# Decoder stack with self, cross and causal attention and expert layers

A Trainium2 kernel in raw Bass, and a series of changes to it. Each change is traced through the code, then its result is given.

The kernel runs a decoder over B = 4 batches of S = 256 tokens, as a series of blocks in which every engine has its own stream and semaphores order the engines within a block. In `wide_attention` the tensor engine loops over the batches and, inside each, over PAIRS = 8 head pairs; output projections, and in self-attention the query and key projections, go through the PSUM bank `misc`, value projections and scores through the four banks of `ring`, and attention outputs through `obank`. The scalar engine evacuates `misc`, except for the output projection, and takes the exponentials, the vector engine takes maxima, normalises, writes `oT` and reads the output projection, and `xT` is refilled for each batch by the sync engine (self-attention) or by Pool (cross-attention). The causal block follows the same plan with NG = 4 groups of four heads, Pool copying each batch into `kTb`, `qTb` and `vb`. `misc_done` and `out_done` count finished groups of matmuls into `misc`, and the waits on them are multiples of the batch index plus an offset.

## The inputs

The reference program's inputs, by name, type and shape:

~~~text
x: float32 [4, 256, 128]
ctx_1024: float32 [4, 256, 128]
L0_attn_Wq: float32 [128, 1024]
L0_attn_bq: float32 [1024]
L0_attn_Wk: float32 [128, 1024]
L0_attn_bk: float32 [1024]
L0_attn_Wv: float32 [128, 1024]
L0_attn_bv: float32 [1024]
L0_attn_Wo: float32 [1024, 128]
L0_attn_bo: float32 [128]
L0_xattn_Wq: float32 [128, 1024]
L0_xattn_Wkv: float32 [128, 2048]
L0_xattn_Wo: float32 [1024, 128]
L0_xattn_null_kv: float32 [2, 64]
L0_xattn_q_scale: float32 [64]
L0_xattn_k_scale: float32 [64]
L0_xattn_ln_in_g: float32 [128]
L0_xattn_ln_in_b: float32 [128]
L0_xattn_ln_ctx_g: float32 [128]
L0_xattn_ln_ctx_b: float32 [128]
L0_xattn_ln_out_g: float32 [128]
L0_xattn_ln_out_b: float32 [128]
L0_ffn_ln1_g: float32 [128]
L0_ffn_ln1_b: float32 [128]
L0_ffn_ln2_g: float32 [128]
L0_ffn_ln2_b: float32 [128]
L0_ffn_Wq: float32 [128, 128]
L0_ffn_bq: float32 [128]
L0_ffn_Wk: float32 [128, 128]
L0_ffn_bk: float32 [128]
L0_ffn_Wv: float32 [128, 128]
L0_ffn_bv: float32 [128]
L0_ffn_Wp: float32 [128, 128]
L0_ffn_bp: float32 [128]
L0_ffn_gate_W: float32 [128, 8]
L0_ffn_gate_b: float32 [8]
L0_ffn_exp_W1: float32 [8, 128, 512]
L0_ffn_exp_b1: float32 [8, 512]
L0_ffn_exp_W2: float32 [8, 512, 128]
L0_ffn_exp_b2: float32 [8, 128]
L1_attn_Wq: float32 [128, 128]
L1_attn_bq: float32 [128]
L1_attn_Wk: float32 [128, 128]
L1_attn_bk: float32 [128]
L1_attn_Wv: float32 [128, 128]
L1_attn_bv: float32 [128]
L1_ffn_w1_w: float32 [512, 128]
L1_ffn_w1_s: float32 [512]
L1_ffn_w2_w: float32 [512, 128]
L1_ffn_w2_s: float32 [512]
L1_ffn_h1_w: float32 [512, 512]
L1_ffn_h1_s: float32 [512]
L1_ffn_h2_w: float32 [512, 512]
L1_ffn_h2_s: float32 [512]
L1_ffn_w3_w: float32 [128, 512]
L1_ffn_w3_s: float32 [128]
~~~

## The kernel

This version passes the check below. Parts that the changes do not touch are left out, as marked.

~~~python
from contextlib import ExitStack
import concourse.bass as bass
from concourse import mybir
F32 = mybir.dt.float32
BF16 = mybir.dt.bfloat16
I32 = mybir.dt.int32
U32 = mybir.dt.uint32
ALU = mybir.AluOpType
ACT = mybir.ActivationFunctionType
AX = mybir.AxisListType
B, S, D = 4, 256, 128
P = 128
NC = B * S // P
CB = S // P
H, A = 16, 64
PAIRS = H // 2
HD = D // H
E, FF = 8, 4 * D
FC = FF // P
LN_EPS = 1e-5
NORM_EPS = 1e-12
MASKED = 1e30
COLS = {}
# ... lines 24 to 28 left out
NCOLS = sum(w for _, w in COLS.values())
ROWS = {}
# ... lines 31 to 33 left out
NROWS = sum(w for _, w in ROWS.values())
# ... lines 35 to 37 left out
    def done(self, ins):
        self.n += 1
        ins.then_inc(self.sem, 1)
# ... lines 41 to 43 left out
def decoder(nc, t, upto=99):
    ctx = ExitStack()
    with ctx:
        wide = ctx.enter_context(ExitStack())
        scope = [ctx]
        def sb(name, shape, dt=F32):
            return scope[0].enter_context(nc.sbuf_tensor(name, shape, dt))
        def sem(name):
            return ctx.enter_context(nc.semaphore(name))
# ... lines 53 to 58 left out
        CONSTS = [-0.5, LN_EPS, float(A) ** 0.5, -float(A) ** 0.5]
# ... lines 60 to 110 left out
        with nc.Block() as block:
            @block.sync
            def _(sp):
                sp.dma_start(cols[:, :], t["cols"]).then_inc(loadA, 16)
                sp.dma_start(A_wv[:, :], t["A_wv"]).then_inc(loadAw, 16)
                sp.dma_start(A_wk[:, :], t["A_wk"]).then_inc(loadAw, 16)
                sp.dma_start(x_res[:, :, :], t["x"].rearrange("(j p) d -> p j d", p=P)).then_inc(loadA, 16)
                sp.dma_start(B_wkv[:, :], t["B_wkv"]).then_inc(loadB, 16)
                sp.dma_start(B_wo[:, :, :], t["B_wo"].rearrange("(a p) d -> p a d", p=P)).then_inc(loadB, 16)
            @block.scalar
            def _(act):
                act.dma_start(A_wq[:, :], t["A_wq"]).then_inc(loadAw, 16)
                act.dma_start(A_wo[:, :, :], t["A_wo"].rearrange("(a p) d -> p a d", p=P)).then_inc(loadAw, 16)
                act.dma_start(rows[:, :], t["rows"].partition_broadcast(P)).then_inc(loadA, 16)
                act.dma_start(ctx_tok[:, :, :], t["ctx"].rearrange("(j p) d -> p j d", p=P)).then_inc(loadB, 16)
                act.dma_start(B_wq[:, :], t["B_wq"]).then_inc(loadB, 16)
            @block.gpsimd
            def _(pool):
                nc.gpsimd.memset(ident[:, :], 0.0).then_inc(cst, 1)
                pool.wait_ge(cst, 1)
                nc.gpsimd.affine_select(out=ident[:, :], in_=ident[:, :], compare_op=ALU.not_equal, fill=1.0,
                                        base=0, pattern=[[-1, P]], channel_multiplier=1).then_inc(cst, 1)
                nc.gpsimd.memset(ones[:, :], 1.0).then_inc(cst, 1)
                for k, value in enumerate(CONSTS):
                    nc.gpsimd.memset(const[:, k, :], value).then_inc(cst, 1)
            @block.vector
            def _(dve):
                for i in range(2):
                    nc.vector.memset(kz[i][:, :, :], 0.0)
                ch = Chain(dve, dch0)
                dve.wait_ge(loadA, 48)
                ch.done(nc.vector.tensor_scalar(cols[:, 0:PAIRS], cols[:, 0:PAIRS], -float(A) ** -0.5, None, ALU.mult))
                bo = row("A_bo").unsqueeze(1).broadcast_to([P, NC, D])
                ch.done(nc.vector.tensor_tensor(x_res[:, :, :], x_res[:, :, :], bo, ALU.add))
        U = CB * PAIRS
        TL = 3
        RING = 4
        ring = ctx.enter_context(nc.psum_tensor("ring", [P, RING, 512], F32))
        ptb = ctx.enter_context(nc.psum_tensor("ptb", [P, CB, 512], F32))
        obank = ctx.enter_context(nc.psum_tensor("obank", [P, 512], F32))
        misc = ctx.enter_context(nc.psum_tensor("misc", [P, 512], F32))
        def wide_attention(name, cross):
            xT_ready = sem(name + "_xT_ready")
            ring_done = sem(name + "_ring_done")
            ring_free = sem(name + "_ring_free")
            misc_done, misc_free = sem(name + "_misc_done"), sem(name + "_misc_free")
            max_ready, exp_done = sem(name + "_max_ready"), sem(name + "_exp_done")
            norm_done = sem(name + "_norm_done")
# ... lines 159 to 163 left out
            qsum_ready, ksum_ready, krn_ready = sem(name + "_qsum"), sem(name + "_ksum"), sem(name + "_krn")
            PRE = 3 * RING if cross else RING
            NR = PRE + U
            M0 = 1 if cross else 0
            NM = M0 + PAIRS + (2 if cross else 1)
            DSTEPS = 5 * PAIRS + 9 if cross else PAIRS + 2
            PSTEPS = 4 if cross else 1
            lnum = 2 if cross else 1
            wq, wo = (B_wq, B_wo) if cross else (A_wq, A_wo)
            with nc.Block() as block:
                @block.sync
                def _(sp):
                    if not cross:
                        with sp.Fori(0, B) as b:
                            sp.wait_ge(misc_done, NM * b)
                            sp.dma_start(xT[:, :], t["xT"][b]).then_inc(xT_ready, 16)
                @block.tensor
                def _(pe):
                    pe.sem_inc(pt_done, 4)
                    pe.sem_inc(o_done, 2)
                    pe.wait_ge(loadB if cross else loadAw, 64)
                    with pe.Fori(0, B) as b:
                        def ring_bank(r):
                            pe.wait_ge(ring_free, NR * b + r + 1)
                            return ring[:, r % RING, :]
                        def misc_bank(m):
                            pe.wait_ge(misc_free, NM * b + m + 1)
                            return misc
                        pe.wait_ge(xT_ready, 2 * b + 2 if cross else 16 * b + 16)
                        for r in range(2 * RING if cross else RING):
                            c, hf = r % RING // 2, r % 2
                            src = cT if cross else xT
                            w = (B_wkv[:, r // 4 * H * A + hf * 512:][:, 0:512]) if cross else A_wv[:, hf * 512:(hf + 1) * 512]
                            nc.tensor.matmul(ring_bank(r), src[:, c * P:(c + 1) * P], w, start=True, stop=True).then_inc(ring_done, 1)
                        if cross:
# ... lines 199 to 211 left out
                            for c in range(CB):
                                nullc = misc[:, 4 * PAIRS:8 * PAIRS].rearrange("p (a c h) -> p a c h", c=CB, h=2)[:, :, c, :]
                                ins = nc.tensor.matmul(nullc, xT[:, c * P:(c + 1) * P], wnull[:, :].rearrange("p (a h) -> p a h", h=2),
                                                       start=True, stop=True)
                            ins.then_inc(misc_done, 1)
                        for p in range(PAIRS + TL + 1):
                            if p < PAIRS:
                                misc_bank(M0 + p)
                                if cross:
                                    if p == 0:
# ... lines 222 to 224 left out
                                else:
                                    nc.tensor.matmul(misc[:, 0:S], wq[:, p * P:(p + 1) * P], xT[:, :], start=True, stop=True)
                                    ins = nc.tensor.matmul(misc[:, S:2 * S], A_wk[:, p * P:(p + 1) * P], xT[:, :], start=True, stop=True)
                                ins.then_inc(misc_done, 1)
                            if 1 <= p <= PAIRS:
                                pe.wait_ge(misc_free, NM * b + M0 + p + 1)
                                q = qT_all[:, p - 1, :] if cross else qT[(p - 1) % 2][:, :]
                                for c in range(CB):
# ... lines 233 to 254 left out
                        if cross:
                            misc_bank(M0 + PAIRS)
                            pe.wait_ge(pnt_ready, b + 1)
                            for c in range(CB):
                                ins = nc.tensor.transpose(misc[0:H, c * P:(c + 1) * P], pnt[:, c, :], ident[:, :])
                            ins.then_inc(misc_done, 1)
                        pe.wait_ge(o_free, PAIRS * b + PAIRS + 1)
                        misc_bank(NM - 1)
                        for c in range(CB):
                            for q in range(PAIRS):
                                ins = nc.tensor.matmul(misc[:, c * D:(c + 1) * D], oT[:, q, c * P:(c + 1) * P], wo[:, q, :],
                                                       start=q == 0, stop=q == PAIRS - 1 and not cross)
                            if cross:
                                ins = nc.tensor.matmul(misc[:, c * D:(c + 1) * D], pnT[:, c * P:(c + 1) * P], nvwo[:, :],
                                                       start=False, stop=True)
                        ins.then_inc(misc_done, 1)
                @block.scalar
                def _(act):
                    act.sem_inc(ring_free, RING)
                    act.sem_inc(misc_free, 1)
                    with act.Fori(0, B) as b:
                        act.wait_ge(o_done, PAIRS * b + 2)
                        for r in range(2 * RING if cross else RING):
                            c, hf = r % RING // 2, r % 2
                            dst = ktok if cross and r < RING else vtok
                            act.wait_ge(ring_done, NR * b + r + 1)
                            nc.scalar.copy(dst[:, c, hf * 512:(hf + 1) * 512], ring[:, r % RING, :]).then_inc(ring_free, 1)
                        if cross:
                            for r in range(2 * RING, PRE):
                                p = 2 * (r - 2 * RING)
                                act.wait_ge(ring_done, NR * b + r + 1)
                                src = ring[:, r % RING, :].rearrange("p (a s) -> p a s", a=2)
                                nc.scalar.activation(qsq[:, p:p + 2, :], src, ACT.Square)
                                nc.scalar.activation(qT_all[:, p:p + 2, :], src, ACT.Copy, scale=nqk[:, 0:1]).then_inc(ring_free, 1)
                            act.wait_ge(misc_done, NM * b + 1)
                            nc.scalar.copy(ssn[:, :], misc[:, 0:8 * PAIRS]).then_inc(misc_free, 1)
                        for p in range(PAIRS + 1):
                            if p < PAIRS:
                                act.wait_ge(misc_done, NM * b + M0 + p + 1)
                                if p >= 2:
                                    act.wait_ge(ring_done, NR * b + PRE + CB * (p - 1))
                                lo, hi = slice(0, A), slice(A, P)
                                if cross:
                                    nc.scalar.copy(kz[p % 2][lo, 0, :], misc[lo, 0:S])
                                    ins = nc.scalar.copy(kz[p % 2][hi, 1, :], misc[hi, 0:S])
                                else:
                                    nc.scalar.activation(qT[p % 2][:, :], misc[:, 0:S], ACT.Identity, bias=col("A_bq", p), scale=-float(A) ** -0.5)
                                    nc.scalar.activation(kz[p % 2][lo, 0, :], misc[lo, S:2 * S], ACT.Identity, bias=col("A_bk", p, 0, A))
                                    ins = nc.scalar.activation(kz[p % 2][hi, 1, :], misc[hi, S:2 * S], ACT.Identity, bias=col("A_bk", p, A, P))
                                ins.then_inc(misc_free, 1)
                            if 1 <= p:
                                q = p - 1
                                act.wait_ge(max_ready, PAIRS * b + q + 1)
                                act.wait_ge(pt_done, PAIRS * b + q + 1)
                                for c in range(CB):
                                    for h in range(2):
                                        if cross and c + h == 0:
                                            nc.scalar.activation(pn[:, q, :, :], pnarg[:, q, :, :], ACT.Exp)
                                        ins = nc.scalar.activation(
                                            probs[q % 4][:, c, h, :], ring[:, (PRE + CB * q + c) % RING, h * S:(h + 1) * S], ACT.Exp,
                                            bias=negmax[:, q, c, h:h + 1], scale=nrq[:, q, c, h:h + 1] if cross else -1.0,
                                            accum_out=sums[:, q, c, h:h + 1])
                                    ins.then_inc(ring_free, 1)
                        if cross:
                            act.wait_ge(misc_done, NM * b + M0 + PAIRS + 1)
                            nc.scalar.copy(pnT[:, :], misc[0:H, 0:S]).then_inc(misc_free, 1)
                @block.vector
                def _(dve):
                    dve.sem_inc(pt_free, 1)
                    dve.sem_inc(o_free, 1)
                    with dve.Fori(0, B) as b:
                        ch = Chain(dve, dve_steps, DSTEPS * b)
                        if cross:
                            k3 = ktok[:, :, :].rearrange("p c (h a) -> p (c h) a", a=A)
                            dve.wait_ge(ring_free, NR * b + RING + RING)
                            ch.step(nc.vector.tensor_tensor(ksq[:, :, :], k3, k3, ALU.mult))
                            ch.step(nc.vector.tensor_reduce(kss[:, :], ksq[:, :, :], AX.X, ALU.add))
                            nc.vector.tensor_scalar(kss[:, :], kss[:, :], NORM_EPS ** 2, None, ALU.max).then_inc(ksum_ready, 1)
                            dve.wait_ge(krn_ready, b + 1)
                            nc.vector.tensor_tensor(k3, k3, krn[:, :].unsqueeze(2).broadcast_to([P, CB * H, A]), ALU.mult).then_inc(khat_ready, 1)
                            dve.wait_ge(misc_free, NM * b + 2)
                            nc.vector.tensor_scalar(rqt[:, :], ssn[:, 0:4 * PAIRS], NORM_EPS ** 2, None, ALU.max).then_inc(qsum_ready, 1)
                            dve.wait_ge(rq_ready, b + 1)
                        for p in range(1, PAIRS + TL + 2):
                            if TL < p <= PAIRS + TL:
                                q = p - TL - 1
                                dve.wait_ge(o_done, PAIRS * b + q + 1)
                                dve.wait_ge(pt_done, PAIRS * b + q + 1 + 4)
                                nc.vector.tensor_copy(probsT[q % 2][:, :, :, :].rearrange("p h k (c q) -> p c (h k) q", c=CB),
                                                      ptb[:, :, :].rearrange("p c (k q) -> p c k q", q=P)).then_inc(pt_free, 1)
                            if TL + 2 <= p:
                                q = p - TL - 2
                                dve.wait_ge(o_done, PAIRS * b + q + 1 + 2)
                                if q == 0:
                                    dve.wait_ge(misc_done, NM * b)
                                if cross:
                                    nc.vector.tensor_copy(oT[:, q, :], obank[:, 0:S]).then_inc(o_free, 1)
                                else:
                                    nc.vector.tensor_scalar(oT[:, q, :], obank[:, 0:S], col("A_bv", q), None, ALU.add).then_inc(o_free, 1)
                            if 2 <= p <= PAIRS + 1:
                                q = p - 2
                                dve.wait_ge(ring_free, NR * b + PRE + CB * (q + 1) + RING)
                                if cross:
                                    ch.step(nc.vector.tensor_tensor(sums[:, q, :, :], sums[:, q, :, :], pn[:, q, :, :], ALU.add))
                                ch.step(nc.vector.reciprocal(rsum[:, q, :, :], sums[:, q, :, :]))
                                for c in range(CB):
                                    for h in range(2):
                                        pr = probs[q % 4][:, c, h, :]
                                        ins = nc.vector.tensor_scalar(pr, pr, rsum[:, q, c, h:h + 1], None, ALU.mult)
                                ins.then_inc(norm_done, 1)
                            if p <= PAIRS:
                                q = p - 1
                                dve.wait_ge(ring_done, NR * b + PRE + CB * (q + 1))
                                r = (PRE + CB * q) % RING
                                ins = nc.vector.tensor_reduce((mins if cross else negmax)[:, q, :, :],
                                                              ring[:, r:r + CB, :].rearrange("p c (h k) -> p c h k", h=2), AX.X, ALU.min)
                                if cross:
                                    ch.step(ins)
                                    ch.step(nc.vector.tensor_tensor(mins[:, q, :, :], mins[:, q, :, :], nulls(q), ALU.min))
                                    ch.step(nc.vector.tensor_tensor(negmax[:, q, :, :], mins[:, q, :, :], prq[:, q, :, :], ALU.mult))
                                    ins = nc.vector.tensor_tensor(pnarg[:, q, :, :], negmax[:, q, :, :], snr[:, q, :, :], ALU.add)
                                ins.then_inc(max_ready, 1)
                        if cross:
                            ins = nc.vector.tensor_tensor(pnt[:, :, :].rearrange("p c (a h) -> p a c h", h=2), pn[:, :, :, :], rsum[:, :, :, :], ALU.mult)
                            ins.then_inc(pnt_ready, 1)
                        dve.wait_ge(misc_done, NM * b + NM)
                        out = misc[:, 0:CB * D].rearrange("p (c d) -> p c d", c=CB)
                        xb = x_res[:, bass.ds(CB * b, CB), :]
                        if cross:
                            nc.vector.tensor_copy(y[:, :, :], out).then_inc(misc_free, 1)
                            dve.wait_ge(misc_free, NM * b + NM + 1)
                            ln_stats(ch, lambda i: y[:, i, :], CB).then_inc(stat, 1)
                            dve.wait_ge(rstd_ready, lnum * b + 1)
                            for c in range(CB):
                                ins = nc.vector.tensor_scalar(y2[:, c, :], y[:, c, :], mv[:, c, 0:1], rstd[:, c:c + 1], ALU.subtract, ALU.mult)
                            ch.step(ins)
                            ch.step(nc.vector.tensor_tensor(y2[:, :, :], y2[:, :, :], row("B_out_g").unsqueeze(1).broadcast_to([P, CB, D]), ALU.mult))
                            ch.step(nc.vector.tensor_tensor(y2[:, :, :], y2[:, :, :], row("B_out_b").unsqueeze(1).broadcast_to([P, CB, D]), ALU.add))
                            ch.step(nc.vector.tensor_tensor(y[:, :, :], y2[:, :, :], xb, ALU.add))
                        else:
                            nc.vector.tensor_tensor(y[:, :, :], out, xb, ALU.add).then_inc(misc_free, 1)
                            dve.wait_ge(misc_free, NM * b + NM + 1)
                        ln_stats(ch, lambda i: y[:, i, :], CB).then_inc(stat, 1)
                        dve.wait_ge(rstd_ready, lnum * b + lnum)
                        for c in range(CB):
                            ins = nc.vector.tensor_scalar(x_res[:, bass.ds(CB * b + c, 1), :], y[:, c:c + 1, :], mv[:, c, 0:1], rstd[:, c:c + 1],
                                                          ALU.subtract, ALU.mult)
                        ch.step(ins)
                        assert ch.n == DSTEPS
                @block.gpsimd
                def _(pool):
                    with pool.Fori(0, B) as b:
                        ch = Chain(pool, pool_steps, PSTEPS * b)
                        if cross:
                            pool.wait_ge(misc_done, NM * b)
                            nc.gpsimd.tensor_copy(cT[:, :], cn_all[:, bass.ds(S * b, S)]).then_inc(xT_ready, 1)
                            nc.gpsimd.tensor_copy(xT[:, :], xn_all[:, bass.ds(S * b, S)]).then_inc(xT_ready, 1)
                            pool.wait_ge(ksum_ready, b + 1)
                            nc.gpsimd.tensor_tensor(krn[:, :], kss[:, :], half[:, 0:CB * H], ALU.pow).then_inc(krn_ready, 1)
                            pool.wait_ge(qsum_ready, b + 1)
                            rq4 = lambda x: x[:, :, :, :].rearrange("p a c h -> p (a c h)")
                            ch.step(nc.gpsimd.tensor_tensor(rqt[:, :], rqt[:, :], half[:, 0:4 * PAIRS], ALU.pow))
                            nc.gpsimd.tensor_tensor(rq4(prq), rqt[:, :], const[:, 2, 0:4 * PAIRS], ALU.mult)
                            ch.step(nc.gpsimd.tensor_tensor(rq4(nrq), rqt[:, :], const[:, 3, 0:4 * PAIRS], ALU.mult))
                            nc.gpsimd.tensor_tensor(rq4(snr), rq4(nrq), ssn[:, 4 * PAIRS:], ALU.mult).then_inc(rq_ready, 1)
                        for i in range(lnum):
                            pool.wait_ge(stat, lnum * b + i + 1)
                            ln_power(ch, CB).then_inc(rstd_ready, 1)
                        assert ch.n == PSTEPS
# ... lines 424 to 439 left out
        def normalise_all(name, src, dst, gain, bias):
            stat, rs, hat_ready, tr_done = sem(name + "_stat"), sem(name + "_rstd"), sem(name + "_hat"), sem(name + "_tr")
            steps, psteps = sem(name + "_steps"), sem(name + "_psteps")
            with nc.Block() as block:
                @block.vector
                def _(dve):
                    ch = Chain(dve, steps)
                    ln_stats(ch, lambda i: src[:, i, :], NC).then_inc(stat, 1)
                    dve.wait_ge(rs, 1)
                    for i in range(NC):
                        nc.vector.tensor_scalar(hat[:, i, :], src[:, i, :], mv[:, i, 0:1], rstd[:, i:i + 1], ALU.subtract, ALU.mult)\
                            .then_inc(hat_ready, 1)
                    for g in range(NC // 4):
                        dve.wait_ge(tr_done, g + 1)
                        nc.vector.tensor_scalar(dst[:, g * 512:(g + 1) * 512], ring[:, g, :], gain, bias, ALU.mult, ALU.add)
                @block.gpsimd
                def _(pool):
                    pool.wait_ge(stat, 1)
                    ln_power(Chain(pool, psteps), NC).then_inc(rs, 1)
                @block.tensor
                def _(pe):
                    for i in range(NC):
                        pe.wait_ge(hat_ready, i + 1)
                        ins = nc.tensor.transpose(ring[:, i // 4, (i % 4) * P:(i % 4 + 1) * P], hat[:, i, :], ident[:, :])
                        if i % 4 == 3:
                            ins.then_inc(tr_done, 1)
        if upto > 0:
            b_steps, b_pow, b_ss, b_nv, b_blk = sem("b_steps"), sem("b_pow"), sem("b_ss"), sem("b_nv"), sem("b_blk")
            with nc.Block() as block:
# ... lines 469 to 492 left out
                @block.gpsimd
                def _(pool):
                    pool.wait_ge(b_ss, 1)
                    nc.gpsimd.tensor_scalar(nks[:, :], nks[:, :], NORM_EPS ** 2, None, ALU.max).then_inc(b_ss, 1)
                    pool.wait_ge(b_ss, 2)
                    nc.gpsimd.tensor_tensor(nks[:, :], nks[:, :], half[:, 0:1], ALU.pow).then_inc(b_pow, 1)
                @block.tensor
                def _(pe):
                    pe.wait_ge(loadB, 64)
                    pe.wait_ge(b_blk, 1)
                    for q in range(PAIRS):
                        ins = nc.tensor.matmul(misc[0:H, 0:D], nvz[:, q, :], B_wo[:, q, :], start=q == 0, stop=q == PAIRS - 1)
                    ins.then_inc(b_nv, 1)
# ... lines 506 to 510 left out
        if upto > 1:
            G = 4
            NG = H // G
            TU = 3
# ... lines 515 to 537 left out
            with nc.Block() as block:
# ... lines 539 to 549 left out
                @block.gpsimd
                def _(pool):
                    nc.gpsimd.memset(hmask[:, :], 1.0).then_inc(c_cst, 1)
                    nc.gpsimd.memset(causal[:, :], 0.0).then_inc(c_cst, 1)
                    nc.gpsimd.tensor_copy(identb[:, :], ident[:, :])
                    pool.wait_ge(c_cst, 2)
                    nc.gpsimd.affine_select(out=hmask[:, :], in_=hmask[:, :], compare_op=ALU.is_ge, fill=0.0,
                                            base=0, pattern=[[-HD, H]], channel_multiplier=1).then_inc(c_cst, 1)
                    pool.wait_ge(c_cst, 3)
                    nc.gpsimd.affine_select(out=hmask[:, :], in_=hmask[:, :], compare_op=ALU.is_ge, fill=0.0,
                                            base=HD - 1, pattern=[[HD, H]], channel_multiplier=-1)
# ... lines 561 to 575 left out
                def _(act):
                    for i, (dst, bias) in enumerate([(qTc, cbq), (kTc, col("C_bk"))]):
                        for g in range(2):
                            act.wait_ge(c_done, 2 * i + g + 1)
                            if i == 0:
                                act.wait_ge(c_vz, 1)
                            nc.scalar.activation(dst[:, g * 512:(g + 1) * 512], ring[:, 2 * i + g, :], ACT.Identity, bias=bias,
                                                 scale=-float(HD) ** -0.5 if i == 0 else 1.0)
                @block.vector
                def _(dve):
                    nc.vector.tensor_scalar(cbq, col("C_bq"), -float(HD) ** -0.5, None, ALU.mult).then_inc(c_vz, 1)
                    nc.vector.memset(vpad[:, :, :, :], 0.0).then_inc(c_vz, 1)
                    dve.wait_ge(c_vz, 2)
                    for g in range(2):
                        dve.wait_ge(c_done, 5 + g)
                        nc.vector.tensor_copy(vpad[:, 4 * g:4 * g + 4, :, 0:HD], ptb[:, g, :].rearrange("p (c h d) -> p c h d", c=4, d=HD))
            NU = NG * TU
            s_done, s_free, max_ready = sem("C_s_done"), sem("C_s_free"), sem("C_max_ready")
            norm_done, pt_done, pt_free = sem("C_norm_done"), sem("C_pt_done"), sem("C_pt_free")
            o_done, o_free, out_done, out_free = sem("C_o_done"), sem("C_o_free"), sem("C_out_done"), sem("C_out_free")
            in_ready, kz_ready, c_steps = sem("C_in_ready"), sem("C_kz_ready"), sem("C_steps")
            CSTEPS = NG + 2
            tiles = [(range(0, 4), 0), (range(0, 2), 1), (range(2, 4), 1)]
            stat_of = [0, 4, 6]
            with nc.Block() as block:
                @block.gpsimd
                def _(pool):
                    with pool.Fori(0, B) as b:
                        pool.wait_ge(out_done, b)
                        nc.gpsimd.tensor_copy(kTb[:, :], kTc[:, bass.ds(S * b, S)]).then_inc(in_ready, 1)
                        nc.gpsimd.tensor_copy(qTb[:, :], qTc[:, bass.ds(S * b, S)]).then_inc(in_ready, 1)
                        nc.gpsimd.tensor_copy(vb[:, :, :], vpad[:, bass.ds(CB * b, CB), :, :].rearrange("p c h d -> p c (h d)")).then_inc(in_ready, 1)
                @block.tensor
                def _(pe):
                    pe.sem_inc(pt_done, 12)
                    pe.sem_inc(o_done, 2)
                    with pe.Fori(0, B) as b:
                        pe.wait_ge(in_ready, 3 * b + 3)
                        for p in range(NG + 3):
                            if p < NG:
                                pe.wait_ge(kz_ready, NG * b + p + 1)
                                for u, (heads, c) in enumerate(tiles):
                                    r = TU * p + u
                                    pe.wait_ge(s_free, NU * b + r + 1)
                                    h0, nh, nk = G * p + heads[0], len(heads), (c + 1) * P
                                    nc.tensor.matmul(ring[:, r % 4, :], qTb[:, c * P:(c + 1) * P], kzn[:, h0:h0 + nh, 0:nk],
                                                     start=True, stop=True)
                                    nc.tensor.matmul(ring[:, r % 4, :].rearrange("p (h k) -> p h k", h=nh)[:, :, c * P:nk], identb[:, :],
                                                     causal[:, :].unsqueeze(1).broadcast_to([P, nh, P]), start=False, stop=True,
                                                     skip_group_check=True).then_inc(s_done, 1)
                            if 2 <= p < NG + 2:
# ... lines 627 to 646 left out
                        for c in range(CB):
                            for q in range(NG):
                                ins = nc.tensor.matmul(misc[:, c * D:(c + 1) * D], oTn[:, q, c * P:(c + 1) * P], C_wp[:, q, :],
                                                       start=q == 0, stop=q == NG - 1)
                        ins.then_inc(out_done, 1)
                @block.scalar
                def _(act):
                    act.sem_inc(s_free, 4)
                    with act.Fori(0, B) as b:
                        for p in range(NG):
# ... lines 657 to 667 left out
                def _(dve):
                    dve.sem_inc(pt_free, 2)
                    dve.sem_inc(o_free, 1)
                    dve.sem_inc(out_free, 1)
                    with dve.Fori(0, B) as b:
                        ch = Chain(dve, c_steps, CSTEPS * b)
                        for p in range(NG + 5):
# ... lines 675 to 682 left out
                                dve.wait_ge(o_done, NG * b + q + 1)
                                for u, (heads, c) in enumerate(tiles):
                                    r = TU * q + u
                                    dve.wait_ge(pt_done, NU * b + r + 1 + 12)
                                    src = ptb[:, r % 2, :].rearrange("p (h q) -> p h q", q=P)
                                    if c == 0:
                                        dst = prT[q % 2][:, :, 0, 0:P]
                                    else:
                                        dst = prT[q % 2][:, heads[0]:heads[0] + 2, :, P:S].rearrange("p h k q -> p (h k) q")
                                    nc.vector.tensor_copy(dst, src).then_inc(pt_free, 1)
                            if 5 <= p:
                                q = p - 5
                                dve.wait_ge(o_done, NG * b + q + 1 + 2)
                                if q == 0:
                                    dve.wait_ge(out_done, b)
                                nc.vector.tensor_scalar(oTn[:, q, :], obank[:, 0:S], col("C_bv", q), None, ALU.add).then_inc(o_free, 1)
                            if 2 <= p < NG + 2:
                                q = p - 2
                                dve.wait_ge(s_free, NU * b + TU * (q + 1) + 4)
                                ch.step(nc.vector.reciprocal(nrs[:, q, :], nsum[:, q, :]))
                                for u, (heads, c) in enumerate(tiles):
                                    nk = (c + 1) * P
                                    for k in range(len(heads)):
                                        m = stat_of[u] + k
                                        a = pr[:, q, u, k * nk:(k + 1) * nk]
                                        ins = nc.vector.tensor_scalar(a, a, nrs[:, q, m:m + 1], None, ALU.mult)
                                ins.then_inc(norm_done, 1)
                            if 1 <= p < NG + 1:
                                q = p - 1
                                for u, (heads, c) in enumerate(tiles):
                                    r = TU * q + u
                                    dve.wait_ge(s_done, NU * b + r + 1)
                                    nc.vector.tensor_reduce(nmax[:, q, stat_of[u]:stat_of[u] + len(heads)],
                                                            ring[:, r % 4, :].rearrange("p (h k) -> p h k", h=len(heads)), AX.X, ALU.min)\
                                        .then_inc(max_ready, 1)
                        xb = x_res[:, bass.ds(CB * b, CB), :]
                        dve.wait_ge(out_done, b + 1)
                        ch.step(nc.vector.tensor_tensor(y[:, :, :], misc[:, 0:CB * D].rearrange("p (c d) -> p c d", c=CB),
                                                        row("C_bp").unsqueeze(1).broadcast_to([P, CB, D]), ALU.add))
                        ch.step(nc.vector.tensor_tensor(y2[:, :, :], y[:, :, :], xb, ALU.add))
                        nc.vector.tensor_scalar(x1[:, bass.ds(CB * b, CB), :], y2[:, :, :], 0.0, None, ALU.add).then_inc(out_free, 1)
                        nc.vector.tensor_tensor(xb, y2[:, :, :], xb, ALU.add)
                        assert ch.n == CSTEPS
            narrow.close()
            scope[0] = ctx
            moe = ctx.enter_context(ExitStack())
            scope[0] = moe
            W1 = [sb(f"W1_{i}", [P, FF]) for i in range(2)]
            W2 = [sb(f"W2_{i}", [P, FC, D]) for i in range(2)]
            b1 = [sb(f"b1_{i}", [P, FC]) for i in range(2)]
            mid = [sb(f"mid{i}", [P, FC, 512]) for i in range(2)]
# ... lines 734 to 741 left out
            with nc.Block() as block:
                @block.gpsimd
                def _(pool):
                    nc.gpsimd.iota(iot[:, :], [[1, E]], 0, 0).then_inc(g_io, 1)
                    pool.wait_ge(g_io, 1)
                    nc.gpsimd.tensor_copy(iof[:, :], iot[:, :]).then_inc(g_io, 1)
                @block.tensor
# ... lines 749 to 763 left out
                def _(act):
                    act.wait_ge(g_gap, 1)
                    nc.scalar.activation(e2[:, :], gap[:, :], ACT.Exp).then_inc(g_exp, 1)
# ... lines 767 to 795 left out
            EPL = 2
            VU = 2 * EPL
            w_ready = [sem(f"w_ready{k}") for k in range(EPL)]
            m_done, m_free, e_done, e_free = map(sem, ["m_done", "m_free", "e_done", "e_free"])
            with nc.Block() as block:
                @block.sync
                def _(sp):
                    with sp.Fori(0, E // EPL) as i:
                        for k in range(EPL):
                            sp.wait_ge(e_done, VU * i + 2 * k + 2)
                            sp.dma_start(W1[k][:, :], t["M_w1"][bass.ds(EPL * i + k, 1)].rearrange("e p f -> p (e f)")).then_inc(w_ready[k], 16)
                            sp.dma_start(b1[k][:, :], t["M_b1"][bass.ds(EPL * i + k, 1)].rearrange("e p c -> p (e c)")).then_inc(w_ready[k], 16)
                            sp.dma_start(W2[k][:, :, :], t["M_w2"][bass.ds(EPL * i + k, 1)].rearrange("e p c d -> p (e c) d")).then_inc(w_ready[k], 16)
                @block.tensor
                def _(pe):
                    pe.sem_inc(e_done, VU)
                    with pe.Fori(0, E // EPL) as i:
                        for v in range(VU + 1):
# ... lines 814 to 830 left out
                def _(act):
                    act.sem_inc(m_free, 4)
                    with act.Fori(0, E // EPL) as i:
                        for v in range(VU):
                            act.wait_ge(e_done, VU * i + v + 3)
                            for hc in range(FC):
                                act.wait_ge(m_done, FC * VU * i + FC * v + hc + 1)
                                nc.scalar.activation(mid[v % 2][:, hc, :], ring[:, hc, :], ACT.Gelu,
                                                     bias=b1[v // 2][:, hc:hc + 1]).then_inc(m_free, 1)
                @block.vector
                def _(dve):
                    dve.sem_inc(e_free, 2)
                    with dve.Fori(0, E // EPL) as i:
                        for v in range(VU):
                            k, hf = v // 2, v % 2
                            dve.wait_ge(e_done, VU * i + v + 1 + VU)
                            for tc in range(4):
                                j = 4 * hf + tc
                                ins = nc.vector.scalar_tensor_tensor(x_res[:, j, :], ptb[:, v % 2, tc * P:(tc + 1) * P],
                                                                     wts[:, j, bass.ds(EPL * i + k, 1)], x_res[:, j, :], ALU.mult, ALU.add)
                            ins.then_inc(e_free, 1)
            moe.close()
            scope[0] = ctx
            def layernorm_stream(name, last=False):
                stat, rs, hat_ready, tr_done, steps, psteps = [sem(f"{name}_{x}") for x in ("stat", "rstd", "hat", "tr", "steps", "psteps")]
                with nc.Block() as block:
# ... lines 857 to 868 left out
                    @block.gpsimd
                    def _(pool):
                        pool.wait_ge(stat, 1)
                        ln_power(Chain(pool, psteps), NC).then_inc(rs, 1)
                    if not last:
                        @block.tensor
                        def _(pe):
                            for i in range(NC):
                                pe.wait_ge(hat_ready, i + 1)
                                ins = nc.tensor.transpose(ring[:, i // 4, (i % 4) * P:(i % 4 + 1) * P], x_res[:, i, :], ident[:, :])
                                if i % 4 == 3:
                                    ins.then_inc(tr_done, 1)
                    else:
                        @block.sync
                        def _(sp):
                            sp.wait_ge(hat_ready, NC)
                            sp.dma_start(t["out"].rearrange("(j p) d -> p j d", p=P), x_res[:, :, :]).then_inc(stored, 16)
                            sp.wait_ge(stored, 16)
            stored = sem("stored")
            layernorm_stream("Cl")
        if upto > 2:
            over = ctx.enter_context(ExitStack())
            scope[0] = over
            NT = B * (B + 1) // 2
# ... lines 893 to 900 left out
                def _(pe):
                    pe.wait_ge(loadF, 16 * 7)
                    for j in range(NC):
                        if j >= 4:
                            pe.wait_ge(d_evac, j - 3)
                        nc.tensor.matmul(ring[:, j % 4, 0:3 * D], xn_all[:, j * P:(j + 1) * P], D_w[:, :], start=True, stop=True).then_inc(d_mm, 1)
                @block.scalar
                def _(act):
                    act.wait_ge(d_arg, 1)
                    nc.scalar.activation(sc[:, :, :], sc[:, :, :], ACT.Exp, scale=float(HD) ** -0.5).then_inc(d_exp, 1)
# ... lines 911 to 971 left out
                def _(act):
                    for b in range(B):
                        act.wait_ge(e_x1, b + 1)
                        if b >= 2:
                            act.wait_ge(e_out, b - 1)
                        nc.scalar.activation(gl[b % 2][:, :, :].rearrange("p c s -> p (c s)"), ring[:, b, :], ACT.Gelu_apprx_tanh).then_inc(e_gl, 1)
                @block.vector
                def _(dve):
                    for b in range(B):
                        dve.wait_ge(e_gl, b + 1)
                        g = gl[b % 2][:, :, :].rearrange("p c s -> p (c s)")
                        nc.vector.tensor_tensor(g, g, ring[:, b, :], ALU.mult).then_inc(e_h, 1)
                    for k in range(2):
                        dve.wait_ge(e_out, 2 * k + 2)
                        nc.vector.tensor_tensor(x_res[:, 4 * k:4 * k + 4, :], ptb[:, k, :].rearrange("p (j d) -> p j d", d=D), x_res[:, 4 * k:4 * k + 4, :], ALU.add)
# ... lines 987 to 1056 left out
                def _(sp):
                    sp.wait_ge(loadB, 64)
                    if upto > 1:
                        sp.wait_ge(loadF, 16 * 7)
                        sp.wait_ge(loadM, 32)
                    sp.dma_start(t["out"].rearrange("(j p) d -> p j d", p=P), x_res[:, :, :]).then_inc(fin, 16)
                    sp.wait_ge(fin, 16)
# ... lines 1064 to 1108 left out
def kernel(**inputs):
# ... lines 1110 to 1115 left out
    for name, a in layout(inputs).items():
        arrays[f"in_{name}_dram"] = a
        t[name] = nc.dram_tensor(f"in_{name}_dram", a.shape, _mybir.dt.from_np(a.dtype), kind="ExternalInput").ap()
    t["out"] = nc.dram_tensor("out_0_dram", (B * S, D), _mybir.dt.float32, kind="ExternalOutput").ap()
# ... lines 1120 to 1123 left out
~~~

## The check

Each version is built for the chip and then run in the instruction-level simulator with its race detector on. The run must end, and the outputs must be finite and agree with the reference within bounds. A version can fail by a data race (a PSUM bank conflict among them), a semaphore race, a deadlock, NaN or inf, wrong values, a read of memory that it has not written, or a refusal by the build. The simulator fills memory that was never written with NaN and refuses most reads of bytes that still belong to an earlier tile.

## Change 1, to the kernel above

~~~diff
--- before.py
+++ after.py
@@ -346,7 +346,7 @@
                                 q = p - TL - 2
                                 dve.wait_ge(o_done, PAIRS * b + q + 1 + 2)
                                 if q == 0:
-                                    dve.wait_ge(misc_done, NM * b)
+                                    dve.wait_ge(misc_done, NM * b + 1)
                                 if cross:
                                     nc.vector.tensor_copy(oT[:, q, :], obank[:, 0:S]).then_inc(o_free, 1)
                                 else:
~~~

The change raises the vector engine's wait before the first write of `oT` in each batch of `wide_attention` from `NM * b` to `NM * b + 1` on `misc_done`. Two things are to be checked: whether the tensor engine can bring `misc_done` to `NM * b + 1` without needing that write or its `o_free` increment, and whether the previous batch's reads of `oT` are complete when the write starts.

The write for q = 0 comes at p = TL + 2 = 5. At p = 2 the vector engine has already waited for `ring_free` at `NR * b + PRE + CB * (q + 1) + RING` with q = 0: the initial 4, b whole batches, PRE copies and the two increments after pair 0's exponentials. Only the scalar engine gives these, in its own order, and at p = 1 it waits for `misc_done` at `NM * b + M0 + 2` before those exponentials. So `misc_done` has passed `NM * b + 1` before the vector engine gets to p = 5. It was reached without this write of `oT` or its `o_free`, and the raised wait cannot block.

The tensor engine adds NM per batch to `misc_done`: 8 + 1 = 9 in the self pass, 1 + 8 + 2 = 11 in the cross pass. The last of them is on the final projection matmul, after every read of `oT`. By the Trainium skill's "TensorE: Matmul & The Clock Gate" page, matmuls complete in program order. A count of `NM * b + 1` therefore contains the whole projection of batch b - 1, and its reads of `oT` are complete.

Verdict: it passes the check.

Result: the version passed the check.

## Change 2, on top of change 1

~~~diff
--- before.py
+++ after.py
@@ -175,12 +175,13 @@
                 def _(sp):
                     if not cross:
                         with sp.Fori(0, B) as b:
-                            sp.wait_ge(misc_done, NM * b)
+                            sp.wait_ge(misc_done, NM * b + 1)
                             sp.dma_start(xT[:, :], t["xT"][b]).then_inc(xT_ready, 16)
                 @block.tensor
                 def _(pe):
                     pe.sem_inc(pt_done, 4)
                     pe.sem_inc(o_done, 2)
+                    pe.sem_inc(misc_done, 1)
                     pe.wait_ge(loadB if cross else loadAw, 64)
                     with pe.Fori(0, B) as b:
                         def ring_bank(r):
@@ -286,11 +287,11 @@
                                 src = ring[:, r % RING, :].rearrange("p (a s) -> p a s", a=2)
                                 nc.scalar.activation(qsq[:, p:p + 2, :], src, ACT.Square)
                                 nc.scalar.activation(qT_all[:, p:p + 2, :], src, ACT.Copy, scale=nqk[:, 0:1]).then_inc(ring_free, 1)
-                            act.wait_ge(misc_done, NM * b + 1)
+                            act.wait_ge(misc_done, NM * b + 2)
                             nc.scalar.copy(ssn[:, :], misc[:, 0:8 * PAIRS]).then_inc(misc_free, 1)
                         for p in range(PAIRS + 1):
                             if p < PAIRS:
-                                act.wait_ge(misc_done, NM * b + M0 + p + 1)
+                                act.wait_ge(misc_done, NM * b + M0 + p + 2)
                                 if p >= 2:
                                     act.wait_ge(ring_done, NR * b + PRE + CB * (p - 1))
                                 lo, hi = slice(0, A), slice(A, P)
@@ -316,7 +317,7 @@
                                             accum_out=sums[:, q, c, h:h + 1])
                                     ins.then_inc(ring_free, 1)
                         if cross:
-                            act.wait_ge(misc_done, NM * b + M0 + PAIRS + 1)
+                            act.wait_ge(misc_done, NM * b + M0 + PAIRS + 2)
                             nc.scalar.copy(pnT[:, :], misc[0:H, 0:S]).then_inc(misc_free, 1)
                 @block.vector
                 def _(dve):
@@ -377,7 +378,7 @@
                         if cross:
                             ins = nc.vector.tensor_tensor(pnt[:, :, :].rearrange("p c (a h) -> p a c h", h=2), pn[:, :, :, :], rsum[:, :, :, :], ALU.mult)
                             ins.then_inc(pnt_ready, 1)
-                        dve.wait_ge(misc_done, NM * b + NM)
+                        dve.wait_ge(misc_done, NM * b + NM + 1)
                         out = misc[:, 0:CB * D].rearrange("p (c d) -> p c d", c=CB)
                         xb = x_res[:, bass.ds(CB * b, CB), :]
                         if cross:
@@ -406,7 +407,7 @@
                     with pool.Fori(0, B) as b:
                         ch = Chain(pool, pool_steps, PSTEPS * b)
                         if cross:
-                            pool.wait_ge(misc_done, NM * b)
+                            pool.wait_ge(misc_done, NM * b + 1)
                             nc.gpsimd.tensor_copy(cT[:, :], cn_all[:, bass.ds(S * b, S)]).then_inc(xT_ready, 1)
                             nc.gpsimd.tensor_copy(xT[:, :], xn_all[:, bass.ds(S * b, S)]).then_inc(xT_ready, 1)
                             pool.wait_ge(ksum_ready, b + 1)
@@ -601,7 +602,7 @@
                 @block.gpsimd
                 def _(pool):
                     with pool.Fori(0, B) as b:
-                        pool.wait_ge(out_done, b)
+                        pool.wait_ge(out_done, b + 1)
                         nc.gpsimd.tensor_copy(kTb[:, :], kTc[:, bass.ds(S * b, S)]).then_inc(in_ready, 1)
                         nc.gpsimd.tensor_copy(qTb[:, :], qTc[:, bass.ds(S * b, S)]).then_inc(in_ready, 1)
                         nc.gpsimd.tensor_copy(vb[:, :, :], vpad[:, bass.ds(CB * b, CB), :, :].rearrange("p c h d -> p c (h d)")).then_inc(in_ready, 1)
@@ -609,6 +610,7 @@
                 def _(pe):
                     pe.sem_inc(pt_done, 12)
                     pe.sem_inc(o_done, 2)
+                    pe.sem_inc(out_done, 1)
                     with pe.Fori(0, B) as b:
                         pe.wait_ge(in_ready, 3 * b + 3)
                         for p in range(NG + 3):
@@ -694,7 +696,7 @@
                                 q = p - 5
                                 dve.wait_ge(o_done, NG * b + q + 1 + 2)
                                 if q == 0:
-                                    dve.wait_ge(out_done, b)
+                                    dve.wait_ge(out_done, b + 1)
                                 nc.vector.tensor_scalar(oTn[:, q, :], obank[:, 0:S], col("C_bv", q), None, ALU.add).then_inc(o_free, 1)
                             if 2 <= p < NG + 2:
                                 q = p - 2
@@ -716,7 +718,7 @@
                                                             ring[:, r % 4, :].rearrange("p (h k) -> p h k", h=len(heads)), AX.X, ALU.min)\
                                         .then_inc(max_ready, 1)
                         xb = x_res[:, bass.ds(CB * b, CB), :]
-                        dve.wait_ge(out_done, b + 1)
+                        dve.wait_ge(out_done, b + 2)
                         ch.step(nc.vector.tensor_tensor(y[:, :, :], misc[:, 0:CB * D].rearrange("p (c d) -> p c d", c=CB),
                                                         row("C_bp").unsqueeze(1).broadcast_to([P, CB, D]), ALU.add))
                         ch.step(nc.vector.tensor_tensor(y2[:, :, :], y[:, :, :], xb, ALU.add))
~~~

The change has the tensor engine add one to `misc_done` and to `out_done` before its batch loops, and raises by one the printed waits on them, except the `oT` wait already at `NM * b + 1`. Two things are to be checked: whether every wait on either semaphore still stands for the completed work it guards, and whether both added increments arrive without depending on any engine that waits for them.

The matmuls add NM to `misc_done` per batch, 9 in the self pass and 11 in the cross pass, and the new increment adds 1 once. The refills of `xT`, the scalar engine's reads of `misc` and the vector engine's read at `NM * b + NM + 1` each ask for one more, so each needs the same matmul to be complete. The `oT` wait, at `NM * b + 1`, now means the added 1 plus b whole batches, the last closing with the projection that reads `oT`. In the causal block each batch adds 1 to `out_done`: the Pool and `oTn` waits at `b + 1` need b projections, and the read of `misc` at `b + 2` needs b + 1.

`pe.sem_inc(misc_done, 1)` stands ahead of the tensor engine's wait on the loads, and `pe.sem_inc(out_done, 1)` ahead of `pe.wait_ge(in_ready, 3 * b + 3)`. In batch 0 the sync engine and Pool ask for exactly 1 and get it before any refill. Their refills then raise `xT_ready` and `in_ready`, which the tensor engine needs. No circle of waits is closed.

Verdict: it passes the check.

Result: the version passed the check.

## Change 3, on top of change 2

~~~diff
--- before.py
+++ after.py
@@ -175,7 +175,7 @@
                 def _(sp):
                     if not cross:
                         with sp.Fori(0, B) as b:
-                            sp.wait_ge(misc_done, NM * b + 1)
+                            sp.wait_ge(misc_done, NM * b)
                             sp.dma_start(xT[:, :], t["xT"][b]).then_inc(xT_ready, 16)
                 @block.tensor
                 def _(pe):
~~~

The change lowers the sync engine's wait before the load of `xT` in the self-attention pass of `wide_attention` from `NM * b + 1` to `NM * b` on `misc_done`. Two things are to be checked: whether every matmul that reads `xT` for the previous batch is complete when `misc_done` reaches `NM * b`, and whether `xT_ready` reaches `16 * b + 16` only once the load for batch `b` has landed.

In the self-attention pass `misc_done` starts with 1 from `pe.sem_inc(misc_done, 1)` and gains nine per batch, eight from the pairs and one from the projection. The target `NM * b` = 9b is therefore 1 + 9(b - 1) + 8: everything up to the eighth pair of batch b - 1, without its projection. `xT` is read by the value matmuls into `ring` and by the `wq` and `A_wk` matmuls of each pair. The eighth pair's increment is on its `A_wk` matmul, and matmuls complete in program order, so all of these reads are over. The projection that may still run takes `oT` and `wo`.

Each load adds 16 to `xT_ready`, and the tensor engine begins batch b at `16 * b + 16`. The load for batch b + 1 waits for pair groups of batch b, which the tensor engine starts only after that value. Two loads are never in flight on the semaphore together. The Trainium skill's "DMA: Bandwidth & Descriptors" page states that the full 16 means that all data landed, so `16 * b + 16` means batch b is in `xT`.

Verdict: it passes the check.

Result: the version passed the check.

## Change 4, on top of change 2

~~~diff
--- before.py
+++ after.py
@@ -602,7 +602,7 @@
                 @block.gpsimd
                 def _(pool):
                     with pool.Fori(0, B) as b:
-                        pool.wait_ge(out_done, b + 1)
+                        pool.wait_ge(out_done, b)
                         nc.gpsimd.tensor_copy(kTb[:, :], kTc[:, bass.ds(S * b, S)]).then_inc(in_ready, 1)
                         nc.gpsimd.tensor_copy(qTb[:, :], qTc[:, bass.ds(S * b, S)]).then_inc(in_ready, 1)
                         nc.gpsimd.tensor_copy(vb[:, :, :], vpad[:, bass.ds(CB * b, CB), :, :].rearrange("p c h d -> p c (h d)")).then_inc(in_ready, 1)
~~~

The change lowers the Pool engine's wait at the top of each batch in the causal attention block from `b + 1` to `b` on `out_done`. Two things are to be checked: whether `in_ready` at `3 * b + 3` means that the buffers hold batch `b` for as long as the tensor engine works on it, and whether every read of `kTb`, `qTb` and `vb` for the previous batch is complete before the copies overwrite them.

Pool adds 3 to `in_ready` per batch, one for each copy, so `3 * b + 3` says that the copies of batch b were made. It does not say that they still stand. The score matmuls read `qTb` over NG = 4 steps of three tiles, and `kTb`, `qTb` and `vb` carry no batch index. Only Pool's wait on `out_done` can keep the contents in place for that time.

`out_done` holds the 1 from `pe.sem_inc(out_done, 1)` plus one per finished projection. In the version it starts from, batch b asks for b + 1 and so needs b projections. Now batch 1 asks for 1, which stands there with no projection made. Pool passes batch 0 at 0, makes its three copies, passes batch 1 at 1, and writes columns 256 to 511 of `kTc` into `kTb`. Its loop has no other wait, so no reader of batch 0 is ordered ahead of that copy. The write of `kTb` races with batch 0's reads of it, and the copies into `qTb` and `vb` come next with the same lack of order.

Verdict: it fails with a data race.

Result: the version failed with a data race.

~~~text
RaceCondition: Single-core race (core 0)
WRITE(kTb) without proper synchronization with prior op READ(kTb) which is DVE instruction #874, but this WRITE is only synchronized with DVE instructions through #872.
Prior Instruction I-2649 : DVE TensorScalarPtr out=[dt.float32@kzn_set+256:[[4096, 128], [1, 256]]] in=[dt.float32@kTb_set:[[256, 128], [1, 256]], dt.float32@hmask_set+1:[[16, 128], [1, 1]]] op0=AluOpType.mult reverse0=False op1=AluOpType.bypass reverse1=False apply_transpose=False is_tensor_scalar_addr=False is_scalar_tensor_tensor=False is_tensor_tensor_scan=False negate_second_output=False 
Current Instruction I-2307 :  PL TensorCopy out=[dt.float32@kTb_set:[[256, 128], [1, 256]]] in=[dt.float32@kTc_set:R[Pool_tmp_2312][[1024, 128], [1, 256]]]  update:S[C_in_ready]++1
~~~

## Change 5, on top of change 2

~~~diff
--- before.py
+++ after.py
@@ -347,7 +347,7 @@
                                 q = p - TL - 2
                                 dve.wait_ge(o_done, PAIRS * b + q + 1 + 2)
                                 if q == 0:
-                                    dve.wait_ge(misc_done, NM * b + 1)
+                                    dve.wait_ge(misc_done, NM * b)
                                 if cross:
                                     nc.vector.tensor_copy(oT[:, q, :], obank[:, 0:S]).then_inc(o_free, 1)
                                 else:
~~~

The change lowers the vector engine's wait before the first write of `oT` in each batch of `wide_attention` from `NM * b + 1` to `NM * b` on `misc_done`. Two things are to be checked: whether the previous batch's output projection has finished reading `oT` when `oT[:, 0, :]` is rewritten, and whether `obank` holds the finished product for `q == 0` of batch `b` when it is read.

With the 1 from `pe.sem_inc(misc_done, 1)`, a count of `NM * b` stops one short of batch b - 1's projection, so this wait alone no longer covers the reads of `oT`. The vector engine has another one in its own stream. At the end of batch b - 1 it executes `dve.wait_ge(misc_done, NM * b + NM + 1)`, which with b - 1 put in is NM(b - 1) + NM + 1 = `NM * b + 1`. That is the added 1 plus b whole batches, and the final increment is on the last projection matmul, after all reads of `oT`. Every write of batch b follows this wait in program order. In batch 0 there is no earlier batch of the pass.

The read of `obank` is guarded by `dve.wait_ge(o_done, PAIRS * b + q + 1 + 2)`, at q = 0 the value 8b + 3: the initial 2, eight per earlier batch and one for this product. The change leaves that line alone. Before it, `misc_done` at `NM * b + 1` covered only work of earlier batches, so lowering it takes no order away from `obank`. Both places hold.

Verdict: it passes the check.

Result: the version passed the check.
